# A change to a kernel

A Trainium2 kernel in Tile. Each change is traced through the code before it is run; then its result is given, and at the end why.

## The inputs

The reference program's inputs, by name, type and shape:

~~~text
x: float32 [16, 128, 32, 32]
L0_conv_w_qkv: float32 [1536, 128]
L0_conv_b_qkv: float32 [1536]
L0_conv_w_out: float32 [128, 512]
L0_conv_b_out: float32 [128]
L1_conv_w1: float32 [128, 128, 3, 3]
L1_conv_w2: float32 [128, 128, 3, 3]
L1_conv_gamma1: float32 [128]
L1_conv_beta1: float32 [128]
L1_conv_gamma2: float32 [128]
L1_conv_beta2: float32 [128]
~~~

## The kernel

This version passes the check below. Parts that the changes do not touch are left out, as marked.

~~~python
from contextlib import ExitStack, nullcontext
import concourse.bass as bass
import concourse.tile as tile
from concourse import bass_isa, mybir
from concourse.bass import ts
from concourse.masks import make_identity
from concourse._compat import with_exitstack
F32 = mybir.dt.float32
BF16 = mybir.dt.bfloat16
AF = mybir.ActivationFunctionType
ALU = mybir.AluOpType
AX = mybir.AxisListType
PSUM = bass.MemoryType.PSUM
NH = 4
A_LEVELS = 15.0
W_LEVELS = 7.0
BN_EPS = 1e-5
ALPHA_EPS = 1e-12
MAGIC = 12582912.0
FACTOR = 24.0
SUM_LIMIT = 1e20
SUM_RATIO = 8.0
def general_attention(nc, tc, xt, wqkv_sb, bqkv_sb, bv_bc, wo_sb, bo_sb, ident):
    P = 128
    B = len(xt)
    C, N = xt[0].shape
    HALF = 512
    NHF = N // HALF
    NCH = N // P
    IPH = HALF // P
    qscale = float(C) ** -0.5
    with ExitStack() as ph:
        pool = lambda name, bufs, **kw: ph.enter_context(tc.tile_pool(name=name, bufs=bufs, **kw))
# ... lines 34 to 39 left out
        ps_s = pool("ps_s", 2, space=PSUM)
        ps_t = pool("ps_t", 2, space=PSUM)
        ps_m = pool("ps_m", 2, space=PSUM)
        qk, vs, ots, pts = {}, {}, {}, {}
        def project_qk(b, h, part):
            which, hf = divmod(part, NHF)
            if part == 0:
                qk[b, h] = [
                    qkp.tile([P, N], F32, tag=f"qk{w}", name=f"qk{w}_{b}_{h}") for w in range(2)
                ]
            ps = ps_m.tile([P, HALF], F32, tag="mm", name=f"psqk_{b}_{h}_{part}")
# ... lines 51 to 59 left out
        def project_v(b, j):
            if j == 0:
                vs[b] = vp.tile([P, NCH, NH * P], F32, tag="v", name=f"v_{b}")
            ps = ps_m.tile([P, NH * P], F32, tag="mm", name=f"psv_{b}_{j}")
            nc.tensor.matmul(
                ps,
                lhsT=xt[b][:, ts(j, P)],
                rhs=wqkv_sb[:, 2].rearrange("p h o -> p (h o)"),
                start=True,
                stop=True,
            )
            nc.vector.tensor_tensor(vs[b][:, j, :], ps, bv_bc, ALU.add)
        def softmax(b, h, c):
            q, k = qk[b, h]
            ps = ps_s.tile([P, N], F32, tag="s", name=f"pss_{b}_{h}_{c}")
# ... lines 75 to 82 left out
            nmax = smp.tile([P, 1], F32, tag="nmax", name=f"nmax_{b}_{h}_{c}")
            nc.vector.tensor_reduce(nmax, ps, AX.X, ALU.max, negate=True)
            e = ep.tile([P, N], F32, tag="e", name=f"e_{b}_{h}_{c}")
            rsum = smp.tile([P, 1], F32, tag="rsum", name=f"rsum_{b}_{h}_{c}")
            nc.scalar.activation(e, ps, AF.Exp, bias=nmax, accum_out=rsum)
            rinv = smp.tile([P, 1], F32, tag="rinv", name=f"rinv_{b}_{h}_{c}")
# ... lines 89 to 91 left out
        def transpose(b, h, c, e):
            hf, i = divmod(c, IPH)
            if i == 0:
                pts[b, h, hf] = ptp.tile([P, NCH, HALF], F32, tag="pt", name=f"pt_{b}_{h}_{hf}")
            pt = pts[b, h, hf]
            for g in range(NCH // 4):
                ps = ps_t.tile([P, 4, P], F32, tag="t", name=f"pst_{b}_{h}_{c}_{g}")
# ... lines 99 to 105 left out
        def attend(b, h, hf):
            if (h, hf) == (0, 0):
                ots[b] = otp.tile([P, NH, N], F32, tag="ot", name=f"ot_{b}")
            pt = pts.pop((b, h, hf))
            ps = ps_m.tile([P, HALF], F32, tag="mm", name=f"psa_{b}_{h}_{hf}")
            for j in range(NCH):
# ... lines 112 to 117 left out
                )
            nc.scalar.copy(ots[b][:, h, ts(hf, HALF)], ps)
        def project_out(b, hf):
            ps = ps_m.tile([P, HALF], F32, tag="mm", name=f"pso_{b}_{hf}")
            for h in range(NH):
                nc.tensor.matmul(
                    ps,
                    lhsT=wo_sb[:, h, :],
                    rhs=ots[b][:, h, ts(hf, HALF)],
                    start=(h == 0),
                    stop=(h == NH - 1),
                )
            dst = xt[b][:, ts(hf, HALF)]
            nc.vector.scalar_tensor_tensor(dst, ps, bo_sb, dst, ALU.add, ALU.add)
        later = {}
        def at(step, fn, *args):
            later.setdefault(step, []).append((fn, args))
        for part in range(2 * NHF):
            project_qk(0, 0, part)
        for j in range(NCH):
            project_v(0, j)
        heads = [(b, h) for b in range(B) for h in range(NH)]
        n_steps = len(heads) * NCH
        step = 0
        while step < n_steps or later:
            if step < n_steps:
                hi, c = divmod(step, NCH)
                b, h = heads[hi]
                e = softmax(b, h, c)
                at(step + 2, transpose, b, h, c, e)
                if c % IPH == IPH - 1:
                    at(step + 3, attend, b, h, c // IPH)
                if (h, c) == (NH - 1, NCH - 1):
                    for hf in range(NHF):
                        at(step + 4 + hf, project_out, b, hf)
                if hi + 1 < len(heads) and c % 2 == 0:
                    project_qk(*heads[hi + 1], c // 2)
                if h == NH - 1 and b + 1 < B:
                    project_v(b + 1, c)
            for fn, args in later.pop(step, ()):
                fn(*args)
            step += 1
def fast_path(
    nc, tc, x, xturned, wqk, wvo, bo, bnp, x1d, y1d, out, bo_sb, bnp_sb, quad, wq, sc, flag, conv_weights,
    constants,
):
    P = 128
    B, C, N = x.shape
    HALF = 512
    NHF = N // HALF
    NCH = N // P
    Q = 32
    W = 32
    H = N // W
    NTAP = 9
    RPH = HALF // W
    NPAD = 3
    qscale = float(C) ** -0.5
    outer = ExitStack()
    keep = outer.enter_context(tc.tile_pool(name="keep", bufs=1))
    padp = outer.enter_context(tc.tile_pool(name="pad", bufs=1))
    qtp = outer.enter_context(tc.tile_pool(name="qt", bufs=2))
    sums = keep.tile([P, B * NH, N // Q], F32, name="sums")
    ones = sums[:, 0 : 2 * P // (N // Q), :].rearrange("p g k -> p (g k)")
    nc.gpsimd.memset(ones, 1.0)
    STATS = nc.vector.BN_STATS_DIM
    early = [keep.tile([P, (B - 1) * NHF, STATS], F32, name=f"early{n}") for n in range(2)]
    late = [
        keep.tile([P, 3 + 3 * STATS], F32, name=f"late{n}") for n in range(2)
# ... lines 187 to 189 left out
    AWAY = range(2, B - 1)
    ys = [None if b in AWAY else keep.tile([P, N], F32, name=f"y{b}") for b in range(B)]
    pads = []
    for i in range(NPAD):
        t = padp.tile([P, H + 2, W + 2], BF16, name=f"pad{i}")
        nc.gpsimd.memset(t, 0.0)
        pads.append(t)
    def quantize(b, src, scale, bias, r0=0, r1=H):
        cut = slice(r0 * W, r1 * W)
        t = qtp.tile([P, (r1 - r0) * W], F32, tag="qt", name="qt")
        if b == B - 1 and scale == A_LEVELS and r1 == H:
            nc.vector.tensor_scalar(t, src[:, cut], scale, 0.0, ALU.mult, ALU.max)
        else:
            nc.scalar.activation(t, src[:, cut], AF.Relu, bias=bias, scale=scale)
        nc.vector.tensor_scalar(t, t, A_LEVELS, MAGIC, ALU.min, ALU.add)
        into = pads[b % NPAD][:, r0 + 1 : r1 + 1, 1 : W + 1]
        t = t.rearrange("p (h w) -> p h w", w=W)
        if b == B - 1:
            return nc.vector.tensor_scalar(into, t, MAGIC, FACTOR, ALU.subtract, ALU.mult)
        return nc.vector.tensor_scalar(into, t, MAGIC, None, ALU.subtract)
    def place(n, b, i):
        if b < B - 1:
            return early[n][:, b * NHF + i, :]
        k = 3 + i * STATS
        return late[n][:, k : k + STATS]
    def gather(n):
        nc.vector.bn_aggr(late[n][:, 1:3], early[n].rearrange("p g s -> p (g s)"))
        nc.vector.tensor_scalar(
            late[n][:, 2:3], late[n][:, 2:3], float((B - 1) * N), None, ALU.mult
        )
    def conv(pool, tag, b, n, r, rows=RPH, group=None, after=None):
        ps = pool.tile([P, rows, W], F32, tag=tag, name=f"psc{n}_{b}_{r}")
        for tap in range(NTAP):
            dy, dx = divmod(tap, 3)
            last = nc.tensor.matmul(
                ps,
                lhsT=wq[n][:, tap, :],
# ... lines 227 to 230 left out
        ps = ps.rearrange("p h w -> p (h w)")
        if group is not None:
            with tc.issue_after(after) if after else nullcontext():
                nc.vector.bn_stats(place(n, b, group), ps)
        nc.scalar.copy(ys[b][:, r * W : (r + rows) * W], ps)
        return last
    def statistics(b, n):
        for hf in range(NHF):
            last = nc.vector.bn_stats(place(n, b, hf), ys[b][:, ts(hf, HALF)])
        return last
    gs = keep.tile([P, 2], F32, name="gs")
    be = keep.tile([P, 2], F32, name="be")
    eps = keep.tile([P, 1], F32, name="eps")
    STEP = 128.0
    cleared = nc.gpsimd.memset(eps, BN_EPS)
    down = keep.tile([P, 1], F32, name="down")
    nc.gpsimd.memset(down, -STEP)
    ss = keep.tile([P, 2], F32, name="ss")
    def bn_constants():
        for n, mult in enumerate((A_LEVELS, 1.0)):
            over = 1.0 / FACTOR if n == 0 else 1.0
            gamma, beta = bnp_sb[:, 2 * n : 2 * n + 1], bnp_sb[:, 2 * n + 1 : 2 * n + 2]
            nc.vector.tensor_scalar(gs[:, n : n + 1], gamma, sc[n], mult * over, ALU.mult, ALU.mult)
            shift = STEP if n == 0 else 0.0
            nc.vector.tensor_scalar(be[:, n : n + 1], beta, mult, shift, ALU.mult, ALU.add)
            nc.vector.tensor_scalar(ss[:, n : n + 1], sc[n], sc[n], over * over, ALU.mult, ALU.mult)
    def bn_params(n):
        new = lambda what: keep.tile([P, 1], F32, name=f"{what}{n}")
        mv = keep.tile([P, 2], F32, name=f"mv{n}")
# ... lines 260 to 276 left out
    ext = keep.tile([P, 2, B], F32, name="ext")
    def sums_range(b):
        flat = sums[:, b * NH : (b + 1) * NH, :].rearrange("p g k -> p (g k)")
        nc.vector.tensor_reduce(ext[:, 0, b : b + 1], flat, AX.X, ALU.min)
        nc.vector.tensor_reduce(ext[:, 1, b : b + 1], flat, AX.X, ALU.max)
    def check_sums():
        sums_range(B - 1)
        bad = keep.tile([P, 1], F32, name="bad")
        even = keep.tile([P, B], F32, name="even")
# ... lines 286 to 292 left out
        worst = keep.tile([P, 1], F32, name="worst")
        nc.gpsimd.partition_all_reduce(worst, bad, P, bass_isa.ReduceOp.max)
        return worst
    with ExitStack() as ph:
        pool = lambda name, bufs, **kw: ph.enter_context(tc.tile_pool(name=name, bufs=bufs, **kw))
        once = pool("once", 1)
        xp = pool("x", 2)
        up = pool("u", 2)
        xtp = pool("xt", 3)
        zp = pool("z", 1)
        pjp = pool("pj", 1)
        ep = pool("e", 3)
        esp = pool("es", 2)
# ... lines 306 to 309 left out
        accp = pool("acc", 2)
        stp = pool("stage", 1)
        ps_s = pool("ps_s", 3, space=PSUM)
        ps_a = pool("ps_a", 1, space=PSUM)
        ps_m = pool("ps_m", 1, space=PSUM)
        PH = P // 2
        TOP, BOTTOM = slice(0, PH), slice(PH, P)
        LANES = (TOP, BOTTOM)
        NK = NCH // 2
        xt, us, xts, es, sides, avs, psa, accs, evs = {}, {}, {}, {}, {}, {}, {}, {}, {}
        zs, pjs, vlast = {}, {}, []
        exps, sums_added, attended, quantized, pe = [], [], [], [], []
        stepped = []
        combined = {}
        heads = [(b, h) for b in range(B) for h in range(NH)]
        LAST = len(heads) - 1
        def product(out_, lhsT, rhs, start=True, stop=True):
            with tc.issue_after(pe[0]) if pe else nullcontext():
                done = nc.tensor.matmul(out_, lhsT=lhsT, rhs=rhs, start=start, stop=stop)
            pe[:] = [done.ins]
            return done
        lane = [0]
        def halves(out_, lhsT, rhs, start=True, stop=True):
            for t in (lane[0], 1 - lane[0]):
                done = product(out_[LANES[t]], lhsT(t), rhs, start, stop)
            return done
        def load(b, queue=nc.sync):
            xt[b] = xp.tile([P, N], F32, tag="x", name=f"x{b}")
            queue.dma_start(out=xt[b], in_=x[b])
        wqk_sb = once.tile([P, NH, 2 * P + 1], F32, tag="rows", name="wqk_sb")
        wvo_sb = once.tile([P, NH, 2 * P + 1], F32, tag="tiles", name="wvo_sb")
        xt[0] = xp.tile([P, N], F32, tag="x", name="x0")
        nc.sync.dma_start(out=wqk_sb[0 : P // 2, 0], in_=wqk[0 : P // 2, 0])
        nc.scalar.dma_start(out=wqk_sb[P // 2 :, 0], in_=wqk[P // 2 :, 0])
        for hf in range(NHF):
            for i, queue in enumerate((nc.sync, nc.scalar)):
                half = (ts(i, P // 2), ts(hf, HALF))
                queue.dma_start(out=xt[0][half], in_=x[0][half])
        def load_turned(b, j, queue=nc.sync):
            xts[b, j] = xtp.tile([P, 7, 2, PH], F32, tag="xt", name=f"xt_{b}_{j}")
            queue.dma_start(out=xts[b, j][:, 0:4], in_=xturned[b, j])
        def load_rest(behind):
            with tc.issue_after(behind):
                nc.scalar.dma_start(out=wqk_sb[:, 1:], in_=wqk[:, 1:])
                nc.scalar.dma_start(out=bo_sb, in_=bo)
                nc.scalar.dma_start(out=bnp_sb, in_=bnp)
                load_turned(0, 1)
                nc.sync.dma_start(out=wvo_sb, in_=wvo)
        def warm_up(n):
            for _ in range(n):
                product(unread, ones[:, 0:P], ones)
        at_sb = once.tile([P, NH, P], F32, name="at_sb")
        au_sb = once.tile([P, NH], F32, name="au_sb")
        bt_sb = once.tile([P, NH, P], F32, name="bt_sb")
        wb_sb = once.tile([P, 7, 2, PH], F32, name="wb_sb")
        bl_sb = once.tile([P, 2, P], F32, name="bl_sb")
        bo2_sb = once.tile([P, 1], F32, name="bo2_sb")
        def fold_a(h):
            wq_h, wk_h, bq_h = wqk_sb[:, h, 0:P], wqk_sb[:, h, P : 2 * P], wqk_sb[:, h, 2 * P :]
            if h == 0:
                ps = ps_m.tile([P, P], F32, tag="mm", name=f"ps_a_{h}")
                bias = ps_a.tile([P, 1], F32, tag="a1", name="ps_a_bias")
            else:
                ps = ps_s.tile([P, P + 1], F32, tag="s", name=f"ps_a_{h}")
                bias = ps[:, P:]
            product(ps[:, 0:P], wq_h, wk_h)
            product(bias, wk_h, bq_h)
            nc.vector.tensor_scalar(at_sb[:, h, :], ps[:, 0:P], qscale, None, ALU.mult)
            folded = nc.vector.tensor_scalar(au_sb[:, h : h + 1], bias, qscale, None, ALU.mult)
# ... lines 379 to 381 left out
        def differences(v):
            nc.vector.tensor_tensor(v[:, S2], v[:, S3], v[:, A22], ALU.subtract)
            nc.vector.tensor_tensor(
                v[:, S1 : S4 + 1],
                v[:, A11 : A12 + 1],
                v[:, S2 : S2 + 1].to_broadcast([P, 2, *v.shape[2:]]),
                ALU.add,
            )
        def turned_differences(b, j):
            v = xts[b, j]
            nc.vector.tensor_tensor(v[:, S3], v[:, S3], v[:, A11], ALU.subtract)
            differences(v)
        def fold_b():
            ps = ps_m.tile([P, NH, P], F32, tag="mm", name="ps_b")
            for h in range(NH):
                product(ps[:, h, :], wvo_sb[:, h, 0:P], wvo_sb[:, h, P : 2 * P])
            nc.scalar.copy(bt_sb, ps)
        def place_b():
            for a in range(2):
                nc.scalar.copy(
                    wb_sb[:, 2 * a : 2 * a + 2],
                    bt_sb[:, :, LANES[a]].rearrange("p (q c) o -> p c q o", c=2),
                )
            nc.vector.tensor_tensor(wb_sb[:, S3], wb_sb[:, S3], wb_sb[:, A11], ALU.subtract)
            differences(wb_sb)
            nc.scalar.copy(bl_sb, bt_sb[:, 2:4])
            nc.vector.tensor_tensor(
                bl_sb[:, 0, BOTTOM], bt_sb[:, 2, BOTTOM], bt_sb[:, 2, TOP], ALU.subtract
            )
        def fold_bo():
            ps = ps_s.tile([P, 1], F32, tag="s", name="ps_bo")
            for h in range(NH):
                product(
                    ps,
                    wvo_sb[:, h, P : 2 * P],
                    wvo_sb[:, h, 2 * P :],
                    start=(h == 0),
                    stop=(h == NH - 1),
                )
            nc.vector.tensor_tensor(bo2_sb, ps, bo_sb, ALU.add)
        def project_u(g, hf, ps=None):
            b, h = heads[g]
            if hf == 0:
                us[g] = up.tile([P, N], F32, tag="u", name=f"u_{g}")
            if ps is None:
                ps = ps_m.tile([P, HALF], F32, tag="mm", name=f"psu_{g}_{hf}")
# ... lines 428 to 435 left out
        A11, A12, S3, A22, S2, S1, S4 = range(7)
        B12, B11, B22, B21, T4, T3, T2 = range(7)
        T1 = B12
        def project_v(k, pool_, tag):
            b = B - 1
            ps = pool_.tile([P, 2, 2 * P], F32, tag=tag, name=f"psv_{k}")
# ... lines 442 to 444 left out
            if k == 0:
                vlast.append(zp.tile([P, NK, 7, 2, PH], F32, tag="z", name="vlast"))
# ... lines 447 to 452 left out
        def keys_of(b, h, k):
            if b == B - 1 and h >= 2:
                return vlast[0][:, k, :, h - 2]
            return xts[b, k // 2][:, :, k % 2]
        def score(ps, b, g, j, queries, cut=slice(0, HALF)):
            halves(ps[:, cut], lambda t: xt[b][:, ts(2 * j + t, PH)], us[g][:, queries])
        def mix(e):
            nc.vector.tensor_tensor(e[:, T3], e[:, B12], e[:, B22], ALU.add)
            nc.vector.tensor_tensor(
                e[:, T1 : T2 + 1 : T2 - T1], e[:, B12 : B11 + 1], e[:, B11 : T3 + 1 : T3 - B11], ALU.subtract
            )
            return nc.vector.tensor_tensor(e[:, T4], e[:, T2], e[:, B21], ALU.add)
        def scores(g, k):
            b, h = heads[g]
            e = es[g, k] = ep.tile([P, 7, HALF], F32, tag="e", name=f"e_{g}_{k}")
            tiles = ((0, 1), (1, 1), (0, 0), (1, 0))
            for i, (c, m) in enumerate(tiles[2:] + tiles[:2] if (g, k) == (0, 0) else tiles):
                ps = ps_s.tile([P, HALF], F32, tag="s", name=f"pss_{g}_{k}_{i}")
# ... lines 471 to 477 left out
            if k == 0:
                sides[g] = esp.tile([P, NHF, HALF], F32, tag="es", name=f"es_{g}")
# ... lines 480 to 482 left out
        def attend(g, k):
            b, h = heads[g]
            e, v = es.pop((g, k)), keys_of(b, h, k)
            if k == 0:
                psa[g] = [
                    ps_a.tile([P, HALF], F32, tag=f"a{i}", name=f"psa_{g}_{i}") for i in range(4)
# ... lines 489 to 504 left out
        def evacuate(g):
            evs[g] = [evp.tile([P, HALF], F32, tag=f"s{i}", name=f"ev_{g}_{i}") for i in range(4)]
            for to, ps in zip(evs[g], psa.pop(g)):
                nc.scalar.copy(to, ps)
        def combine(g, part):
            sa, sb, s3, sd = evs[g]
            if part == 0:
                y = avs[g, "y"] = evp.tile([P, HALF], F32, tag="y", name=f"y_{g}")
                nc.scalar.copy(y[TOP], s3[BOTTOM])
                nc.scalar.copy(y[BOTTOM], sd[TOP])
                nc.scalar.copy(sd[TOP], sd[BOTTOM])
                nc.vector.tensor_tensor(y, sa, y, ALU.add)
                return
            y = avs[g, "y"]
            if part == 1:
                nc.scalar.copy(s3[BOTTOM], y[TOP])
                nc.vector.tensor_tensor(y, y, s3, ALU.add)
            elif part == 2:
                nc.scalar.copy(sa[BOTTOM], y[BOTTOM])
                avs[g] = avp.tile([P, N], F32, tag="av", name=f"av_{g}")
                nc.vector.tensor_tensor(avs[g][:, HALF:], y, sd, ALU.add)
                nc.vector.tensor_tensor(avs[g][:, 0:HALF], sa, sb, ALU.add)
                evs.pop(g), avs.pop((g, "y"))
        def quadrant_sums(total):
            n = total.shape[1] // Q
            part = smp.tile([P, n], F32, tag=f"part{n}", name="part")
            nc.vector.tensor_reduce(
                part,
                total.rearrange("p (k c) -> p k c", c=Q),
                AX.X,
                ALU.add,
                apply_transpose=True,
            )
            return part
        def sum_up(g):
            with tc.issue_after(combined[g + 1, 0]) if g + 1 < LAST else nullcontext():
                sides[g] = quadrant_sums(sides[g].rearrange("p a n -> p (a n)"))
        def inverse_sums(g, part, cut):
            n = (cut.stop - cut.start) // Q
            rinv = sums[:, g, cut.start // Q : cut.stop // Q]
            if g == LAST:
                ps = ps_m.tile([P, n], F32, tag="mm", name=f"psr_{g}_{cut.start}")
                w = part.shape[1] // n
                for i in range(w):
                    product(ps, quad, part[:, ts(i, n)], start=(i == 0), stop=(i == w - 1))
                nc.vector.reciprocal(rinv, ps)
            else:
                side = smp.tile([Q, P // Q, n], F32, tag="side", name=f"side_{g}")
                for a in range(P // Q):
                    nc.vector.tensor_copy(side[:, a, :], part[ts(a, Q), :])
                total = smp.tile([Q, n], F32, tag="total", name=f"total_{g}")
                nc.vector.tensor_reduce(total, side.rearrange("p a k -> p k a"), AX.X, ALU.add)
                first, second = total[:, 0 : n // 2], total[:, n // 2 :]
                nc.vector.tensor_tensor(first, first, second, ALU.add)
                nc.vector.reciprocal(rinv[0:Q, :], total)
                for a in range(1, P // Q):
                    nc.vector.tensor_copy(rinv[ts(a, Q), :], rinv[0:Q, :])
            rb = rbp.tile([P, N], F32, tag="rb", name=f"rb_{g}")[:, cut]
            nc.vector.transpose(rb, rinv.unsqueeze(2).to_broadcast([P, n, Q]))
            return rb
        def normalise(g):
            b, h = heads[g]
            rb = inverse_sums(g, sides.pop(g), slice(0, N))
            av = avs.pop(g)
            if b == B - 1:
                nc.vector.tensor_tensor(av, av, rb, ALU.mult)
                if h < 2:
                    avs[g] = av
                    return
                nc.vector.tensor_tensor(accs[b], accs[b], av, ALU.add)
                nc.vector.scalar_tensor_tensor(accs[b], accs[b], bo2_sb, xt[b], ALU.add, ALU.add)
                return
            if h % 2 == 0:
                zs[b] = zp.tile([P, 7, HALF], F32, tag="z", name=f"z_{b}_{h}")
            z = zs[b]
# ... lines 580 to 585 left out
        def project_plain(g, m):
            b, h = heads[g]
            av = avs[g]
            ps = ps_m.tile([P, HALF], F32, tag="mm", name=f"pso_{g}_{m}")
            halves(ps, lambda t: bt_sb[:, h, LANES[t]], av[:, ts(m, HALF)])
            if h == 0:
                if m == 0:
                    accs[b] = accp.tile([P, N], F32, tag="acc", name=f"acc_{b}")
                nc.scalar.copy(accs[b][:, ts(m, HALF)], ps)
            else:
                half = accs[b][:, ts(m, HALF)]
                own = pjp.tile([P, HALF], F32, tag=("sa", "sb")[m], name=f"own_{m}")
                nc.scalar.copy(own, ps)
                nc.vector.tensor_tensor(half, half, own, ALU.add)
            if m:
                avs.pop(g)
        def project_out(b, pair, bank):
            z = zs[b]
            four = [
                [(0, A11, B11)],
                [(1, A22, T4), (0, A12, B21)],
                [(1, S2, T2), (0, S4, B22)],
                [(1, S1, T1)],
            ]
            four[3 * pair].append((1 - pair, S3, T3))
            ps = ps_m.tile([P, HALF], F32, tag="mm", name=f"pso_{b}_{pair}_{bank}")
            for t, weight, head in four[bank]:
                product(ps[LANES[t]], wb_sb[:, weight, pair], z[:, head])
            if (b, pair) not in pjs:
                names = ("sa", "sb", "s3", "sd", "y", "s2")
                pjs[b, pair] = [
                    pjp.tile([P, HALF], F32, tag=n, name=f"{n}_{b}_{pair}") for n in names
                ]
            sa, sb, s3, sd, y, s2 = pjs[b, pair]
            if bank == 0:
                if pair == 0:
                    nc.scalar.copy(sa, ps)
                    nc.scalar.copy(y[BOTTOM], ps[BOTTOM])
                else:
                    nc.scalar.copy(sa[TOP], ps[TOP])
            elif bank == 1:
                nc.scalar.copy(sb, ps)
            elif bank == 2:
                nc.scalar.copy(s3[TOP], ps[TOP])
                nc.scalar.copy(s2[TOP], ps[BOTTOM])
            else:
                nc.scalar.copy(sd[BOTTOM], ps[BOTTOM])
                nc.scalar.copy(sd[TOP], ps[BOTTOM])
                if pair == 1:
                    nc.scalar.copy(y[BOTTOM], ps[TOP])
        def gather_out(b, pair, part):
            sa, sb, s3, sd, y, s2 = pjs[b, pair]
            if part == 0:
                nc.vector.tensor_tensor(y[TOP], sa[TOP], s2[TOP], ALU.add)
            elif part == 1:
                with tc.issue_after(stepped[1]):
                    nc.scalar.copy(s3[BOTTOM], y[TOP])
                nc.vector.tensor_tensor(y, y, s3, ALU.add)
                with tc.issue_after(stepped[3]):
                    nc.scalar.copy(sa[BOTTOM], y[BOTTOM])
            else:
                pjs.pop((b, pair))
                for half, first, second in ((1, y, sd), (0, sa, sb)):
                    if pair == 0:
                        if half:
                            accs[b] = accp.tile([P, N], F32, tag="acc", name=f"acc_{b}")
                        to = accs[b][:, ts(half, HALF)]
                        nc.vector.tensor_tensor(to, first, second, ALU.add)
                    else:
                        to = accs[b][:, ts(half, HALF)]
                        nc.vector.tensor_tensor(first, first, second, ALU.add)
                        nc.vector.tensor_tensor(to, to, first, ALU.add)
                if pair:
                    nc.vector.scalar_tensor_tensor(accs[b], accs[b], bo2_sb, xt[b], ALU.add, ALU.add)
                    nc.sync.dma_start(out=x1d[b], in_=accs[b])
        GROUPS = [(0, HALF), (HALF, 3 * N // 4), (3 * N // 4, N)]
        FIRST_UNIT = [0, NCH, NCH + NCH // 2, 2 * NCH]
        units, totals = {}, {}
        def group_unit(u):
            i = max(k for k in range(len(GROUPS)) if FIRST_UNIT[k] <= u)
            wide = HALF // (GROUPS[i][1] - GROUPS[i][0])
            return i, [wide * (u - FIRST_UNIT[i]) + m for m in range(wide)]
        def score_unit(u):
            b, h = heads[LAST]
            if u % 4 == 0:
                units[u // 4] = ep.tile([P, 7, HALF], F32, tag="e", name=f"e_{LAST}_{u}")
            e = units[u // 4][:, u % 4]
            i, keys = group_unit(u)
            ps = ps_s.tile([P, HALF], F32, tag="s", name=f"pss_{LAST}_{u}")
            n = HALF // len(keys)
            for m, key in enumerate(keys):
                score(ps, b, LAST, key, slice(*GROUPS[i]), slice(m * n, (m + 1) * n))
            exps[:] = [nc.scalar.activation(e, ps, AF.Exp).ins]
        def attend_unit(u):
# ... lines 680 to 685 left out
            if u == FIRST_UNIT[i]:
                psa[LAST, i] = ps_a.tile([P, HALF], F32, tag=f"a{i}", name=f"psa_{LAST}_{i}")[:, 0:n]
            elif u == FIRST_UNIT[i] + 1:
                if i == 0:
                    sides[LAST] = esp.tile([P, NHF, HALF], F32, tag="es", name=f"es_{LAST}")
                elif i == 2:
                    avs[LAST] = avp.tile([P, N], F32, tag="av", name=f"av_{LAST}")
                totals[i] = sides[LAST][:, i] if i < 2 else avs[LAST][:, 0:HALF]
                nc.vector.tensor_tensor(totals[i], units[(u - 1) // 4][:, (u - 1) % 4], e, ALU.add)
            else:
                nc.vector.tensor_tensor(total, total, e, ALU.add)
            for m, key in enumerate(keys):
                c, k = divmod(key, NK)
                v = keys_of(b, h, k)
                attended[:] = [
                    halves(
                        psa[LAST, i],
                        lambda t: v[:, (A11, S3)[t] + c],
                        e[:, ts(m, n)],
                        start=(key == 0),
# ... lines 706 to 708 left out
            if final:
                avs[LAST, i] = psa[LAST, i]
                sides[LAST, i] = quadrant_sums(total)
            elif u + 1 == FIRST_UNIT[i + 1]:
                if i == 0:
                    avs["last"] = stp.tile([P, N], F32, tag="y", name=f"y_{LAST}")
                avs[LAST, i] = avs["last"][:, slice(*GROUPS[i])]
                nc.scalar.copy(avs[LAST, i], psa[LAST, i])
                sides[LAST, i] = quadrant_sums(total)
        def normalise_group(i):
            b, h = heads[LAST]
            x1 = accs[b]
            cut = slice(*GROUPS[i])
            rb = inverse_sums(LAST, sides.pop((LAST, i)), cut)
            nc.vector.tensor_tensor(rb, avs.pop((LAST, i)), rb, ALU.mult)
            nc.vector.tensor_tensor(x1[:, cut], x1[:, cut], rb, ALU.add)
            done = quantize(b, x1, A_LEVELS, 0.0, cut.start // W, cut.stop // W)
            quantized[:] = [done.ins]
            if i == len(GROUPS) - 1:
                nc.sync.dma_start(out=x1d[b], in_=x1)
        filters = once.tile([P, 6, 3, P], BF16, name="filters")
        taps1 = wq[0].rearrange("p (y x) o -> p y x o", x=3)
        D = H // 4
        PAIRS = ((1, 2), (3, 4), (0, 5))
# ... lines 733 to 749 left out
        def transform_rows(b):
            pad = pads[b % NPAD]
            works[b] = once.tile([P, 6, D, W + 2], BF16, tag="rows", name=f"rows_{b}")
# ... lines 753 to 756 left out
            t = once.tile([P, H + H // 2, row], BF16, tag="tiles", name=f"parts_{b}")
# ... lines 758 to 774 left out
        def rows_of(b, k):
            if k in (0, 5):
                ends = works[b][:, 0:2].rearrange("p k i w -> p (k i w)")
                return ends.rearrange("p (i r w) -> p i r w", r=2, w=W + 2)[:, :, k // 5]
            return works[b][:, k + 1]
        def rows_product(b, pair):
            ps = ps_m.tile([P, 2, D, W], F32, tag="mm", name=f"psw_{b}_{pair}")
# ... lines 782 to 790 left out
            if pair != 1:
                ms[b, pair] = qtp.tile([P, 2, 2, D * W], F32, tag="qt", name=f"m_{b}_{pair}")
# ... lines 793 to 795 left out
        def rows_output(b):
            inner, outer_ = ms.pop((b, 0)), ms.pop((b, 2))[:, 0]
            if b in AWAY:
                ys[b] = stp.tile([P, N], F32, tag="y", name=f"y_{b}")
            both = once.tile([P, 2, 2, D * W], F32, tag="tiles", name=f"both_{b}")
# ... lines 801 to 821 left out
        def first_statistics(b):
            statistics(b, 0)
            if b in AWAY:
                nc.sync.dma_start(out=y1d[b - AWAY.start], in_=ys[b])
        def first_conv(r, rows, group):
            with tc.issue_after(attended[0]):
                attended[:] = [conv(ps_s, "s", B - 1, 0, r, rows, group, quantized[0]).ins]
        def keep_clock():
            ps = ps_a.tile([P, HALF], F32, tag="a1", name="unread")
            flat = wq[0].rearrange("p t o -> p (t o)")
            with tc.issue_after(attended[0]):
                for _ in range(16):
                    nc.tensor.matmul(
                        ps, lhsT=wq[1][:, 0, :], rhs=flat[:, 0:HALF], start=True, stop=True
                    )
        def preload(table):
            last = units[2 * NCH // 4 - 1]
            nc.scalar.activation(keep.tile([P, 1], F32, name="unused"), last[:, 3, HALF - 1 :], table)
        def load_second():
            with tc.issue_after(exps[0]):
                load(1, nc.scalar)
        def late_bn_constants():
            with tc.issue_after(sums_added[0]):
                bn_constants()
        later = {}
        def at(step, half, fn, *args):
            later.setdefault(2 * step + half, []).append((fn, args))
        def run(step, half):
            for fn, args in later.pop(2 * step + half, ()):
                fn(*args)
        unread = ps_a.tile([P, 2 * P], F32, tag="a0", name="unread")
        warm_up(3)
        fold_a(0)
        for hf in range(NHF):
            warm_up(1)
            ps = ps_a.tile([P, HALF], F32, tag=f"a{2 + hf}", name=f"psu_0_{hf}")
# ... lines 858 to 872 left out
        for g in range(LAST):
            b, h = heads[g]
            end = (g + 1) * NK
            at(end + 1, 0, sum_up, g)
            at(end, 1, evacuate, g)
            at(end + 1, 0, combine, g, 0)
            at(end + 1, 1, combine, g, 1)
            at(end + 2, 0, combine, g, 2)
            if b < B - 1:
                at(end + (3 if h % 2 else 5), 0, normalise, g)
            elif g < LAST - 1:
                at(end + 3, 0, normalise, g)
            else:
                at(end + 2, 1, normalise, g)
            at(max(g * NK + 1, 2), 0, project_u, g + 1, 0)
            at(max(g * NK + 2, 3), 0, project_u, g + 1, 1)
            if b < B - 1 and h % 2:
                pair = h // 2
                when = ((5, 1), (6, 1), (7, 0), (7, 1))
                for (step, half), bank in zip(when, ((0, 2, 3, 1), (2, 0, 3, 1))[pair]):
                    at(end + step, half, project_out, b, pair, bank)
                at(end + 8, 0, gather_out, b, pair, 0)
                at(end + 8, 0, gather_out, b, pair, 1)
                at(end + 9, 0, gather_out, b, pair, 2)
            elif b == B - 1 and h < 2:
                for m, (step, half) in enumerate((((4, 1), (5, 1)), ((5, 0), (5, 1)))[h]):
                    at(end + step, half, project_plain, g, m)
            if h == NH - 1:
                at(end + 9, 1, lambda b: quantize(b, accs[b], A_LEVELS, 0.0), b)
                at(end + 10, 0, transform_rows, b)
                at(end + 10, 1, sums_range, b)
                for i in range(len(PAIRS)):
                    at(end + 11 + (i + 1) // 2, (i + 1) % 2, rows_product, b, i)
                at(end + 13, 1, rows_output, b)
                at(end + 14, 0, first_statistics, b)
                if b + 2 < B:
                    at(end + 9, 1, load, b + 2, nc.scalar)
            if h == 2 and b + 1 < B:
                at(end - 2, 0, load_turned, b + 1, 0)
                at(end + 2, 1, turned_differences, b + 1, 0)
                at(end + 3, 0, load_turned, b + 1, 1)
                at(end + 6, 1, turned_differences, b + 1, 1)
        for k, (step, half) in enumerate(((8, 0), (8, 1), (9, 1), (10, 1))):
            at(n_steps - 12 + step, half, project_v, k, *((ps_m, "mm") if k in (0, 3) else (ps_s, "s")))
        at(n_steps + 2, 1, gather, 0)
        for step in range(n_steps):
            g, k = divmod(step, NK)
            scores(g, k)
            run(step, 0)
            if step > 0:
                attend(*divmod(step - 1, NK))
            run(step, 1)
        n_units, lag, next_ = 2 * NCH, 4, 0
        for u in range(n_units):
# ... lines 927 to 954 left out
    with ExitStack() as ph:
        pool = lambda name, bufs, **kw: ph.enter_context(tc.tile_pool(name=name, bufs=bufs, **kw))
# ... lines 957 to 962 left out
        FILTERED = (3, 5, 7, 9, 11, 13)
        D = H // 2
        middle = padf.tile([P, 2, 3, P], BF16, name="middle")
        taps = wq[1].rearrange("p (y x) o -> p y x o", x=3)
        weights = (taps[:, 0], middle[:, 0], middle[:, 1], taps[:, 2])
        filtered_pads = [
            padf.tile([P, H + 2, W + 2], BF16, name=f"padf{i}") for i in range(2)
        ]
        def prepare(behind):
            with tc.issue_after(behind):
                for t in filtered_pads:
                    for edge in (
                        (slice(None), slice(0, H + 2, H + 1), slice(None)),
                        (slice(None), slice(1, H + 1), slice(0, W + 2, W + 1)),
                    ):
                        nc.vector.tensor_copy(t[edge], pads[1][edge])
                nc.vector.tensor_tensor(middle[:, 1], taps[:, 0], taps[:, 2], ALU.add)
                nc.vector.tensor_tensor(middle[:, 0], middle[:, 1], taps[:, 1], ALU.add)
                nc.vector.tensor_tensor(middle[:, 1], middle[:, 1], taps[:, 1], ALU.subtract)
        scale1, bias1 = bn_params(0)
        for lo, hi in ((0, 2), (2, 5), (5, len(AWAY))):
            back = resp.tile([P, hi - lo, N], F32, name=f"back{lo}")
# ... lines 985 to 987 left out
        x1 = resp.tile([P, B, N], F32, name="res")
        for some in (slice(0, B - 1), slice(B - 1, B)):
            nc.sync.dma_start(out=x1[:, some], in_=x1d[some].rearrange("b c n -> c b n"))
        def quantize2(b, r0=0, r1=H):
            pad = filtered_pads[FILTERED.index(b) % 2] if b in FILTERED else pads[b % NPAD]
            t = steps.tile([P, (r1 - r0) * W], BF16, tag="steps", name="steps")
# ... lines 994 to 1007 left out
            rows[b] = rowp.tile([P, 4, D, W + 2], BF16, tag="rows", name=f"rows2_{b}")
# ... lines 1009 to 1015 left out
        def filtered_conv(b):
            m = [None] * 4
            for k in (1, 2, 0, 3):
                m[k] = ps_c.tile([P, D, W], F32, tag="c", name=f"psf_{b}_{k}")
# ... lines 1020 to 1028 left out
            new = lambda what: sump.tile([P, D, W], F32, tag=what, name=f"{what}_{b}")
# ... lines 1030 to 1075 left out
def quantized_convs(nc, tc, xt, wq, sc, bnp_sb, out):
    P = 128
    B = len(xt)
    C, N = xt[0].shape
    HALF = 512
    NHF = N // HALF
    W = 32
    H = N // W
    NTAP = 9
    RPH = HALF // W
    with ExitStack() as ctx:
        const = ctx.enter_context(tc.tile_pool(name="bn", bufs=1))
        padp = ctx.enter_context(tc.tile_pool(name="pad", bufs=1))
        yp = ctx.enter_context(tc.tile_pool(name="y", bufs=1))
        tp = ctx.enter_context(tc.tile_pool(name="tmp", bufs=3))
        ps_c = ctx.enter_context(tc.tile_pool(name="ps_c", bufs=6, space=PSUM))
        pads = []
        for b in range(B):
            t = padp.tile([P, H + 2, W + 2], BF16, tag=f"pad{b}", name=f"pad{b}")
            nc.gpsimd.memset(t, 0.0)
            pads.append(t)
        def quantize(b, src, scale, bias):
            t = tp.tile([P, N], F32, tag="qt", name="qt")
            nc.scalar.activation(t, src, AF.Relu, bias=bias, scale=scale)
            nc.vector.tensor_scalar(t, t, A_LEVELS, MAGIC, ALU.min, ALU.add)
            nc.gpsimd.tensor_scalar(
                pads[b][:, 1 : H + 1, 1 : W + 1],
                t.rearrange("p (h w) -> p h w", w=W),
                MAGIC,
                1.0,
                ALU.subtract,
                ALU.mult,
            )
        def conv(b, n, stats):
            y = yp.tile([P, N], F32, tag=f"y{b}", name=f"y{n}_{b}")
            for hf in range(NHF):
                ps = ps_c.tile([P, RPH, W], F32, tag="c", name=f"psc{n}_{b}_{hf}")
# ... lines 1113 to 1126 left out
        def bn_params(n, stats, mult):
            new = lambda what: const.tile([P, 1], F32, name=f"{what}{n}")
            mv = const.tile([P, 2], F32, name=f"mv{n}")
# ... lines 1130 to 1150 left out
        stats = [
            const.tile([P, B * NHF, nc.vector.BN_STATS_DIM], F32, name=f"stats{n}") for n in range(2)
# ... lines 1153 to 1163 left out
        for b in range(B):
            t = tp.tile([P, N], F32, tag="ot", name="ot")
# ... lines 1166 to 1186 left out
):
    nc = tc.nc
    B, C, N = x.shape
    P = 128
    assert C == P
    NTAP = 9
    Q = 32
    NCH = N // P
    const = ctx.enter_context(tc.tile_pool(name="const", bufs=1))
    bo_sb = const.tile([P, 1], F32, name="bo_sb")
    bnp_sb = const.tile([P, 4], F32, name="bnp_sb")
    ident = const.tile([P, P], F32, name="ident")
    quad = const.tile([P, P], F32, name="quad")
    qrow = const.tile([P, Q], F32, name="qrow")
    def constants(after_pool, after_vector):
        with tc.issue_after(after_pool):
            make_identity(nc, ident)
        with tc.issue_after(after_vector):
            nc.vector.tensor_tensor(qrow, ident[:, 0:Q], ident[:, Q : 2 * Q], ALU.add)
            nc.vector.tensor_tensor(qrow, qrow, ident[:, 2 * Q : 3 * Q], ALU.add)
            nc.vector.tensor_tensor(qrow, qrow, ident[:, 3 * Q : 4 * Q], ALU.add)
            for a in range(P // Q):
                nc.vector.tensor_copy(quad[:, ts(a, Q)], qrow)
    wq, sc = [], []
    for n in range(2):
        wq.append(const.tile([P, NTAP, P], BF16, name=f"wq{n}"))
        sc.append(const.tile([P, 1], F32, name=f"s{n}"))
    def conv_weights(n, wp, behind):
        cw = (cw1, cw2)[n]
        raw = wp.tile([P, NTAP * P], F32, tag="raw", name=f"raw{n}")
        with tc.issue_after(behind):
            nc.scalar.dma_start(out=raw, in_=cw.rearrange("i t o -> i (t o)"))
        pmax = wp.tile([P, 1], F32, name=f"pmax{n}")
        nc.vector.tensor_reduce(pmax, raw, AX.X, ALU.max, apply_absolute_value=True)
        alpha = wp.tile([P, 1], F32, name=f"alpha{n}")
        nc.gpsimd.partition_all_reduce(alpha, pmax, P, bass_isa.ReduceOp.max)
        nc.vector.tensor_scalar(alpha, alpha, ALPHA_EPS, None, ALU.add)
        ralpha = wp.tile([P, 1], F32, name=f"ralpha{n}")
# ... lines 1225 to 1232 left out
    flag = const.tile([1, 1], mybir.dt.int32, name="flag")
# ... lines 1234 to 1238 left out
    with tc.If(rerun > 0):
        with tc.tile_pool(name="xres", bufs=1) as xres:
            xt = []
            for b in range(B):
                t = xres.tile([P, N], F32, tag=f"x{b}", name=f"xg{b}")
                nc.scalar.dma_start(out=t, in_=x[b])
                xt.append(t)
            with tc.tile_pool(name="gen", bufs=1) as gen:
                wqkv_sb = gen.tile([P, 3, NH, P], F32, name="wqkv_sb")
                nc.scalar.dma_start(out=wqkv_sb, in_=wqkvT)
                wo_sb = gen.tile([P, NH, P], F32, name="wo_sb")
                nc.scalar.dma_start(out=wo_sb, in_=wvo[:, :, P : 2 * P])
                bqkv_sb = gen.tile([P, 3, NH], F32, name="bqkv_sb")
                nc.scalar.dma_start(out=bqkv_sb, in_=bqkv)
                bv_bc = gen.tile([P, NH * P], F32, name="bv_bc")
                nc.scalar.dma_start(out=bv_bc, in_=bv.broadcast_to([P, NH * P]))
                general_attention(nc, tc, xt, wqkv_sb, bqkv_sb, bv_bc, wo_sb, bo_sb, ident)
            quantized_convs(nc, tc, xt, wq, sc, bnp_sb, out)
def kernel(
    x,
# ... lines 1259 to 1268 left out
):
# ... lines 1270 to 1299 left out
    nc = bacc.Bacc("TRN2", target_bir_lowering=False, num_devices=1)
    arrays, args = {}, []
    for name, a in laid.items():
        a = np.ascontiguousarray(a)
        arrays[f"in_{name}_dram"] = a
        args.append(
            nc.dram_tensor(
                f"in_{name}_dram", a.shape, mybir.dt.from_np(a.dtype), kind="ExternalInput"
            ).ap()
        )
    args.append(nc.dram_tensor("x1_dram", (b, c, h * w), F32, kind="Internal").ap())
    args.append(nc.dram_tensor("y1_dram", (13, c, h * w), F32, kind="Internal").ap())
    args.append(nc.dram_tensor("out_0_dram", (b, c, h * w), F32, kind="ExternalOutput").ap())
    with tile.TileContext(nc) as tc:
        attention_then_quantized_convs(tc, *args)
    r = run_bass_kernel_spmd(nc, [arrays], core_ids=[0])
    return r.results[0]["out_0_dram"].reshape(b, c, h, w)
~~~

## The check

Each version is built for the chip and then run in the instruction-level simulator with its race detector on. The run must end, and the outputs must be finite and agree with the reference within bounds. A version can fail by a data race, a semaphore race, a deadlock, NaN or inf, wrong values, a read of memory that it has not written, or a refusal by the build. The simulator fills memory that was never written with NaN and refuses most reads of bytes that still belong to an earlier tile. Tile gives a tile its slot at its first write; tiles of one tag take their slots in the order in which the code first writes them, while other ready work may be reordered; a deadlock over slots is found when the kernel is built.

## Change 1, to the kernel above

~~~diff
--- before.py
+++ after.py
@@ -187,7 +187,7 @@
     ]
     for n in range(2):
         nc.gpsimd.memset(late[n][:, 0:1], float((B - 1) * N))
-    AWAY = range(2, B - 1)
+    AWAY = range(0, B - 1)
     ys = [None if b in AWAY else keep.tile([P, N], F32, name=f"y{b}") for b in range(B)]
     pads = []
     for i in range(NPAD):
@@ -299,7 +299,7 @@
         xp = pool("x", 2)
         up = pool("u", 2)
         xtp = pool("xt", 3)
-        zp = pool("z", 1)
+        zp = pool("z", 2)
         pjp = pool("pj", 1)
         ep = pool("e", 3)
         esp = pool("es", 2)
@@ -307,7 +307,7 @@
         evp = pool("ev", 1)
         smp = pool("small", 4)
         rbp = pool("rb", 1)
-        accp = pool("acc", 2)
+        accp = pool("acc", 1)
         stp = pool("stage", 1)
         ps_s = pool("ps_s", 3, space=PSUM)
         ps_a = pool("ps_a", 1, space=PSUM)
@@ -575,18 +575,20 @@
                 nc.vector.scalar_tensor_tensor(accs[b], accs[b], bo2_sb, xt[b], ALU.add, ALU.add)
                 return
             if h % 2 == 0:
-                zs[b] = zp.tile([P, 7, HALF], F32, tag="z", name=f"z_{b}_{h}")
-            z = zs[b]
+                zs[b, h // 2] = zp.tile([P, 7, HALF], F32, tag="z", name=f"z_{b}_{h}")
+            z = zs[b, h // 2]
             for m in range(NHF):
                 nc.vector.tensor_tensor(
                     z[:, 2 * (h % 2) + 1 - m], av[:, ts(m, HALF)], rb[:, ts(m, HALF)], ALU.mult
                 )
             if h % 2:
                 mix(z)
+        W0, W1, W2 = slice(0, HALF), slice(0, HALF // 2), slice(HALF // 2, HALF)
         def project_plain(g, m):
             b, h = heads[g]
             av = avs[g]
-            ps = ps_m.tile([P, HALF], F32, tag="mm", name=f"pso_{g}_{m}")
+            pool_, tag = (ps_s, "s") if (h, m) == (1, 0) else (ps_m, "mm")
+            ps = pool_.tile([P, HALF], F32, tag=tag, name=f"pso_{g}_{m}")
             halves(ps, lambda t: bt_sb[:, h, LANES[t]], av[:, ts(m, HALF)])
             if h == 0:
                 if m == 0:
@@ -599,30 +601,30 @@
                 nc.vector.tensor_tensor(half, half, own, ALU.add)
             if m:
                 avs.pop(g)
-        def project_out(b, pair, bank):
-            z = zs[b]
+        def project_out(b, bank):
             four = [
-                [(0, A11, B11)],
-                [(1, A22, T4), (0, A12, B21)],
-                [(1, S2, T2), (0, S4, B22)],
-                [(1, S1, T1)],
+                [(0, A11, B11, W0), (1, S3, T3, W1)],
+                [(1, A22, T4, W0), (0, A12, B21, W0)],
+                [(1, S2, T2, W0), (0, S4, B22, W0)],
+                [(1, S1, T1, W0), (0, S3, T3, W2)],
             ]
-            four[3 * pair].append((1 - pair, S3, T3))
-            ps = ps_m.tile([P, HALF], F32, tag="mm", name=f"pso_{b}_{pair}_{bank}")
-            for t, weight, head in four[bank]:
-                product(ps[LANES[t]], wb_sb[:, weight, pair], z[:, head])
-            if (b, pair) not in pjs:
+            ps = ps_m.tile([P, HALF], F32, tag="mm", name=f"pso_{b}_{bank}")
+            for pair in range(2):
+                for t, weight, head, cut in four[bank]:
+                    nc.tensor.matmul(
+                        ps[LANES[t], cut],
+                        wb_sb[:, weight, pair],
+                        zs[b, pair][:, head, cut],
+                        start=(pair == 0),
+                        stop=(pair == 1),
+                    )
+            if b not in pjs:
                 names = ("sa", "sb", "s3", "sd", "y", "s2")
-                pjs[b, pair] = [
-                    pjp.tile([P, HALF], F32, tag=n, name=f"{n}_{b}_{pair}") for n in names
-                ]
-            sa, sb, s3, sd, y, s2 = pjs[b, pair]
+                pjs[b] = [pjp.tile([P, HALF], F32, tag=n, name=f"{n}_{b}") for n in names]
+            sa, sb, s3, sd, y, s2 = pjs[b]
             if bank == 0:
-                if pair == 0:
-                    nc.scalar.copy(sa, ps)
-                    nc.scalar.copy(y[BOTTOM], ps[BOTTOM])
-                else:
-                    nc.scalar.copy(sa[TOP], ps[TOP])
+                nc.scalar.copy(sa[TOP], ps[TOP])
+                nc.scalar.copy(y[BOTTOM, W1], ps[BOTTOM, W1])
             elif bank == 1:
                 nc.scalar.copy(sb, ps)
             elif bank == 2:
@@ -631,10 +633,9 @@
             else:
                 nc.scalar.copy(sd[BOTTOM], ps[BOTTOM])
                 nc.scalar.copy(sd[TOP], ps[BOTTOM])
-                if pair == 1:
-                    nc.scalar.copy(y[BOTTOM], ps[TOP])
-        def gather_out(b, pair, part):
-            sa, sb, s3, sd, y, s2 = pjs[b, pair]
+                nc.scalar.copy(y[BOTTOM, W2], ps[TOP, W2])
+        def gather_out(b, part):
+            sa, sb, s3, sd, y, s2 = pjs[b]
             if part == 0:
                 nc.vector.tensor_tensor(y[TOP], sa[TOP], s2[TOP], ALU.add)
             elif part == 1:
@@ -644,20 +645,12 @@
                 with tc.issue_after(stepped[3]):
                     nc.scalar.copy(sa[BOTTOM], y[BOTTOM])
             else:
-                pjs.pop((b, pair))
-                for half, first, second in ((1, y, sd), (0, sa, sb)):
-                    if pair == 0:
-                        if half:
-                            accs[b] = accp.tile([P, N], F32, tag="acc", name=f"acc_{b}")
-                        to = accs[b][:, ts(half, HALF)]
-                        nc.vector.tensor_tensor(to, first, second, ALU.add)
-                    else:
-                        to = accs[b][:, ts(half, HALF)]
-                        nc.vector.tensor_tensor(first, first, second, ALU.add)
-                        nc.vector.tensor_tensor(to, to, first, ALU.add)
-                if pair:
-                    nc.vector.scalar_tensor_tensor(accs[b], accs[b], bo2_sb, xt[b], ALU.add, ALU.add)
-                    nc.sync.dma_start(out=x1d[b], in_=accs[b])
+                pjs.pop(b)
+                acc = accs[b] = accp.tile([P, N], F32, tag="acc", name=f"acc_{b}")
+                nc.vector.tensor_tensor(acc[:, HALF:], y, sd, ALU.add)
+                nc.vector.tensor_tensor(acc[:, 0:HALF], sa, sb, ALU.add)
+                nc.vector.scalar_tensor_tensor(acc, acc, bo2_sb, xt[b], ALU.add, ALU.add)
+                nc.sync.dma_start(out=x1d[b], in_=acc)
         GROUPS = [(0, HALF), (HALF, 3 * N // 4), (3 * N // 4, N)]
         FIRST_UNIT = [0, NCH, NCH + NCH // 2, 2 * NCH]
         units, totals = {}, {}
@@ -886,16 +879,14 @@
                 at(end + 2, 1, normalise, g)
             at(max(g * NK + 1, 2), 0, project_u, g + 1, 0)
             at(max(g * NK + 2, 3), 0, project_u, g + 1, 1)
-            if b < B - 1 and h % 2:
-                pair = h // 2
-                when = ((5, 1), (6, 1), (7, 0), (7, 1))
-                for (step, half), bank in zip(when, ((0, 2, 3, 1), (2, 0, 3, 1))[pair]):
-                    at(end + step, half, project_out, b, pair, bank)
-                at(end + 8, 0, gather_out, b, pair, 0)
-                at(end + 8, 0, gather_out, b, pair, 1)
-                at(end + 9, 0, gather_out, b, pair, 2)
+            if b < B - 1 and h == NH - 1:
+                for bank, (step, half) in ((2, (5, 1)), (1, (6, 1)), (3, (7, 0)), (0, (7, 1))):
+                    at(end + step, half, project_out, b, bank)
+                at(end + 8, 0, gather_out, b, 0)
+                at(end + 8, 0, gather_out, b, 1)
+                at(end + 9, 0, gather_out, b, 2)
             elif b == B - 1 and h < 2:
-                for m, (step, half) in enumerate((((4, 1), (5, 1)), ((5, 0), (5, 1)))[h]):
+                for m, (step, half) in enumerate((((4, 1), (5, 1)), ((4, 1), (5, 0)))[h]):
                     at(end + step, half, project_plain, g, m)
             if h == NH - 1:
                 at(end + 9, 1, lambda b: quantize(b, accs[b], A_LEVELS, 0.0), b)
@@ -1308,7 +1299,7 @@
             ).ap()
         )
     args.append(nc.dram_tensor("x1_dram", (b, c, h * w), F32, kind="Internal").ap())
-    args.append(nc.dram_tensor("y1_dram", (13, c, h * w), F32, kind="Internal").ap())
+    args.append(nc.dram_tensor("y1_dram", (15, c, h * w), F32, kind="Internal").ap())
     args.append(nc.dram_tensor("out_0_dram", (b, c, h * w), F32, kind="ExternalOutput").ap())
     with tile.TileContext(nc) as tc:
         attention_then_quantized_convs(tc, *args)
~~~

### Trace

1. Hunks in the diff's order.
- `AWAY = range(0, B - 1)`: `ys[0]` and `ys[1]` leave `keep`. Those images use `stp` tag "y" and `y1d` slots 0 and 1, so every later `y1d` index shifts by 2.
- `zp` goes from 1 to 2 buffers and `accp` from 2 to 1.
- `normalise`: `zs` is keyed `(b, h // 2)`.
- `W0, W1, W2` are new column slices. `project_plain` takes `ps_s` tag "s" for `(h, m) == (1, 0)`.
- `project_out(b, bank)`: both pairs accumulate in one PSUM bank with `start`/`stop`, through plain `nc.tensor.matmul`. `pjs` is keyed by `b`. The copies of `y` are split by columns.
- `gather_out(b, part)`: one gathering per image. `acc_b` is now first written there.
- Schedule: `project_out` and `gather_out` run only for `h == NH - 1`. `project_plain` for h=1 moves to (4,1) and (5,0).
- `y1_dram` goes from 13 to 15.

2. Sizes. The old 13 equals B - 1 - 2, so B = 16 and there are 64 heads with LAST = 63. `accs` halves are `HALF` wide and `[:, HALF:]` matches a 512-wide `y`, so N = 1024, NCH = 8 and NK = 4. The new 15 equals `len(range(0, 15))`. The store `y1d[b - AWAY.start]` uses 0..14, in bounds. The read back in (0,2), (2,5), (5,len(AWAY)) covers 15; its DMA lines are left out.

3. Do the new accumulation groups clear each other's has_written bits? Bank 0: pair 0 writes TOP over W0 with start, then BOTTOM over 0:256 with start. TOP is partitions 0-63 (quadrants 0 and 1) and BOTTOM is 64-127 (quadrants 2 and 3). The Trainium skill's PSUM page says that a first matmul clears bits of its bank only in the quadrants it writes, so the second start leaves the first group alone. Pair 1 then adds with start=False over the same columns. Bank 3 is BOTTOM full width and TOP over 256:512, again disjoint quadrants. Pair 1 overlaps pair 0's bytes in each region, so Tile orders them even without the `pe` chain. Closed by `start=(pair == 0)` together with `ps[LANES[t], cut]`.

4. Are all bytes of `y` and `sa` written before being read? `y[BOTTOM, W1]` comes from bank 0 BOTTOM 0:256 and `y[BOTTOM, W2]` from bank 3 TOP 256:512, both written. `y[TOP]` comes from `gather_out` part 0, and `sa[BOTTOM]` from part 1. The S3·T3 product is summed over both pairs in each column half, as the earlier two-pass sum was. The copies of unwritten PSUM (bank 0 BOTTOM 256:512, bank 3 TOP 0:256) do not occur. Values agree by linearity.

5. Do the z slots fit? For image b let S = 16b. `z_b_0` is first written at S+9 (h=0: end S+4, plus 5) and `z_b_1` at S+17. `project_out` reads both at S+21.5, 22.5, 23 and 23.5. `z_{b+1}_0` comes at S+25, reusing the slot of `z_b_0`, already read. `z_b_1` follows `z_{b-1}_1`, read last at S+7.5. For `vlast`: `project_v` k=0 at n_steps-4. The heads before LAST take 63·4 = 252 steps, so 248.0; the last reads of `z_14_0` are at 224+23.5 = 247.5. Closed.

6. Does one `acc` buffer suffice for ordinary images? `acc_b` is first written in `gather_out(b, 2)` at end+9 = S+25.0, and read by the DMA to `x1d` and by `quantize` at S+25.5. The next is at S+41. For b = 0: 25 and 41. For b = 7: 137 and 153. For b = 13: 233. These rotate without conflict.

7. What about the last image? `acc_15` is not written by `gather_out` but by `project_plain` with h=0, m=0: `accs[b] = accp.tile(...)` and `nc.scalar.copy(accs[b][:, ts(m, HALF)], ps)`. For g=60, end = 61·4 = 244, and (4,1) gives 248.5. `acc_14` belongs to g=59, end = 240, so `at(end + 9, 0, gather_out, b, 2)` runs at 249.0. So the code writes `acc_15` first and `acc_14` second. Before the change `acc_14` was first written in the pair 0 gathering (g=57, end 232, step 241) and two slots existed. Now there is one slot, and `acc_15` takes it after `acc_13` releases.

8. Can `acc_14` simply wait until `acc_15` is released? A slot is released after all accessors of its tile. Accessors of `acc_15` include, from `project_plain` h=1 (g=61, end 248, steps 252.5 and 253.0): `own = pjp.tile(..., tag=("sa", "sb")[m])`, `nc.scalar.copy(own, ps)`, `nc.vector.tensor_tensor(half, half, own, ALU.add)`. `pjp` has one buffer, so `own_0` needs the slot of `sa_14`. That slot is released only after its last reader, `nc.vector.tensor_tensor(acc[:, 0:HALF], sa, sb, ALU.add)` in `gather_out(14, 2)`. That instruction writes `acc_14`, which waits for the slot that `acc_15` holds.
The cycle is: `acc_14` waits for the release of `acc_15`; that waits for the add of `own_0`; `own_0` waits for `sa_14`; `sa_14` waits for the write of `acc_14`.

9. Could reordering avoid it? Tiles of one tag are first written in code order, so `acc_14` cannot overtake `acc_15`, and `own_0` cannot overtake `sa_14`. A second cycle exists as well: `normalise_group` calls `quantize(15, ...)`, which reads `acc_15` and takes tag "qt" behind the "qt" tiles of `quantize(14)`, which reads `acc_14`. No schedule escapes.

10. Remaining places. Per partition, `z` adds 14336 bytes, `acc` drops 4096 and `keep` drops 8192: growth of 2048 bytes. The total cannot be formed from the printed lines. In the second phase `back0` holds image 0 and 1 in place of `ys[0]` and `ys[1]`; the readers of `back` are left out. `project_plain` on `ps_s` has a [P, 512] FP32 tile, one bank, as other tiles of tag "s".

11. Weighing. The PSUM grouping, the `z` rotation and the arithmetic hold. The single `acc` slot, with `acc_15` written at 248.5 ahead of `acc_14` at 249.0, forms a slot cycle that holds on every schedule and is met when the kernel is built. The forecast is a deadlock; a space refusal is the smaller alternative.

Verdict before the run: it deadlocks (chance of passing: 4 in 100).

### Result

The version deadlocked.

~~~text
DeadlockException: Deadlock detected!
Tile acc_14_12367 (needed by I-12368, InstTensorTensor from kernel.py::650) is waiting for a slot of tag 'acc' of pool 'acc' (bufs=1); all of that tag's slots are held by acc_15_12327.
If the tiles on a line above must be live at the same time, raise bufs= for their tag or give some of them another tag.
  line 1304, in kernel: with tile.TileContext(nc) as tc:
~~~

## Trying a fix

Steps 7 and 8 found this: `acc_14_12367` waits at line 650 for the one slot of `acc` (`bufs=1`), held by `acc_15_12327`. A repair must put image 15's first write after image 14's last read, at 249.5; restoring the second buffer would cost 4096 bytes.

~~~diff
--- before.py
+++ after.py
@@ -887,5 +887,5 @@
                 at(end + 9, 0, gather_out, b, 2)
             elif b == B - 1 and h < 2:
-                for m, (step, half) in enumerate((((4, 1), (5, 1)), ((4, 1), (5, 0)))[h]):
+                for m, (step, half) in enumerate((((5, 1), (5, 1)), ((4, 1), (5, 0)))[h]):
                     at(end + step, half, project_plain, g, m)
             if h == NH - 1:
~~~

Head 60 now projects both halves at 249.5, registered after `quantize` of image 14. So `acc_14` is written, stored and read before `acc_15` takes the slot, and `own_0` comes later still. `av_60` keeps its last read before `av_61` at 250.0. The two "mm" tiles follow one another without a cycle. The risks left are the unprinted SBUF total and the left-out readers of `back`; the patch adds no bytes, so passing is likelier. Chance of passing: 77 in 100.

The patched version passed the check.

The run confirms the order: with head 60's first half at 249.5, the build finds a slot for `acc_15` behind `acc_14`, and the doubts about space and `back` did not show (the patched version was not run on a chip). The patch cures the fault and keeps the whole change: the time that it moves, `(4, 1)` for head 60, is one that change 1 had left as it was. The "must" of the try is stricter than the rule: with one slot it is enough that `acc_14` is first written ahead of `acc_15` in the code and can be released without it. It gives up the gap between the halves: the second product waits for the first's copy, in one "mm" buffer.

## Why change 1 failed

The rule, given with the check, is that tiles of one tag are first written in code order, so with one slot an earlier tile has to be releasable without a later one. In the passing kernel two things protected these lines: `accp` had two slots, and the pair 0 gathering first wrote image 14's tile at 241, ahead of image 15's at 248.5.

On a chip. The build stops while the instructions are being ordered, so no program exists and nothing reaches a chip.

The trace in hindsight. Step 7 decided it, with 248.5 against 249.0 in one slot, and step 8 closed the cycle; its steps 252.5 and 253.0 recount from the numbers given to `at`, while the lines that set `n_steps` and run the steps past the loop are left out. The `z` times of step 5 and the 2048 bytes of step 10 also recount. Step 10 left open the space total and the readers of `back`; the patched version keeps the grouped `project_out`, the two `z` slots, the one `acc` slot and `AWAY`, and it passed, so neither doubt showed there.

To carry over. When a tag loses buffers or the first write of one of its tiles moves, list the first writes of that tag in code order, the differently scheduled last image included. Then check that each holder can be released without a tile that has to wait for its slot.
